# A change to a kernel

A Trainium2 kernel in raw Bass. Each change is traced through the code before it is run; then its result is given, and at the end why.

## The inputs

From the reference program:

~~~python
kernel_name = 'mk_adj_resnorm_d4_adj_r2_bdc6b2'
~~~

The reference program's inputs, by name, type and shape:

~~~text
x: float32 [128, 128, 256]
adj: float32 [128, 128]
L0_gnn_b: float32 [128]
L1_gnn_weight: float32 [256, 256]
L1_gnn_bias: float32 [256]
L2_gnn_w_qkv: float32 [256, 768]
L2_gnn_w_proj: float32 [256, 256]
L2_gnn_b_proj: float32 [256]
L2_gnn_ln_gamma: float32 [256]
L2_gnn_ln_beta: float32 [256]
L3_gnn_Wq: float32 [256, 256]
L3_gnn_bq: float32 [256]
L3_gnn_Wk: float32 [256, 256]
L3_gnn_bk: float32 [256]
L3_gnn_Wv: float32 [256, 256]
L3_gnn_bv: float32 [256]
L3_gnn_Wo: float32 [256, 256]
L3_gnn_bo: float32 [256]
~~~

## The kernel

This version passes the check below.

~~~python
from contextlib import ExitStack
import concourse.bass as bass
from concourse import mybir
F32 = mybir.dt.float32
F32R = mybir.dt.float32r
ALU = mybir.AluOpType
ACT = mybir.ActivationFunctionType
AX_X = mybir.AxisListType.X
P = 128
PAIR = 2
HEADS = 8
NEG_BIG = -1e30
FAR = 3e38
LN_EPS = 1e-5
LAG = {"L0": 0, "L1": 1, "a": 2, "a_tail": 3, "a_out": 4, "c": 5, "c_tail": 6}
LAST_LAG = 7
USES = [
    ("yT", "L1", 0), ("pv_c", "c_tail", 1), ("xT_c", "c", 0),
    ("q_c", "c", 0), ("k_c", "c", 1), ("proj_c", "c_tail", 0), ("v_c", "c", 1),
    ("h1", "L1", 0),
    ("A0", "L0", 1), ("pv_a", "a_tail", 0), ("xT_a", "a", 1),
    ("q_a", "a", 1), ("k_a", "a", 0), ("proj_a", "a_tail", 1), ("v_a", "a", 0),
]
NAMES = [u for u, _, _ in USES]
def gnn_stack_kernel(nc, x, adj, b0, w1, b1, wqkv2, wp2, bp2, gam2, bet2,
                     wq3, bq3, wk3, bk3, wv3, bv3, wo3, bo3, out):
    B, N, D = x.shape
    HD = D // HEADS
    DC = D // P
    GROUPS = B // PAIR
    SCALE = float(HD) ** -0.5
    PERIOD = 2
    HEAD_TURNS = 4
    assert N == P and HD == 32 and DC == 2 and GROUPS % PERIOD == 0
    x_v = x.rearrange("(g b) m d -> g m b d", b=PAIR)
    out_v = out.rearrange("(g b) m d -> g m b d", b=PAIR)
    with ExitStack() as ctx:
        def sb(name, shape):
            return ctx.enter_context(nc.sbuf_tensor(name, shape, F32))
        def halves(name, shape):
            return tuple(ctx.enter_context(nc.sbuf_tensor(f"{name}_{half}", shape, F32R))
                         for half in ("upper", "lower"))
        def ps(name, shape):
            return ctx.enter_context(nc.psum_tensor(name, shape, F32))
        def sem(name):
            return ctx.enter_context(nc.semaphore(name))
        ident = sb("ident", [P, P])
        adj_sb = sb("adj_sb", [P, N])
        adjT = sb("adjT", [P, N])
        w1_sb = halves("w1", [P, DC, D])
        wqkv_sb = {L: halves(f"wqkv_{L}", [P, DC, 3 * D]) for L in "ac"}
        wo_sb = {L: halves(f"wo_{L}", [P, DC, D]) for L in "ac"}
        b0_col = sb("b0_col", [P, 1])
        bq_col = sb("bq_col", [P, DC])
        bk_col = sb("bk_col", [P, DC])
        bv_col = sb("bv_col", [P, DC])
        bv_wide = sb("bv_wide", [P, DC, P])
        b1_row = sb("b1_row", [P, D])
        bp2_row = sb("bp2_row", [P, D])
        gam_row = sb("gam_row", [P, D])
        bet_row = sb("bet_row", [P, D])
        bo_row = sb("bo_row", [P, D])
        neg_half = sb("neg_half", [P, PAIR])
        ones = sb("ones", [P, P])
        bias = {"a": sb("bias_a", [P, N]), "c": sb("bias_c", [P, N])}
        x0 = sb("x0", [P, 2, PAIR, D])
        t0 = sb("t0", [P, PAIR, D])
        mx0 = sb("mx0", [P, PAIR])
        r0 = sb("r0", [P, PAIR])
        x1 = sb("x1", [P, 2, PAIR, D])
        x1b = sb("x1b", [P, PAIR, D])
        yT = halves("yT", [P, PAIR, DC, N])
        h1 = sb("h1_sb", [P, PAIR, D])
        x2 = sb("x2", [P, 2, PAIR, D])
        x2b = sb("x2b", [P, 2, PAIR, D])
        o_sb = sb("o_sb", [P, PAIR, D])
        ox = sb("ox", [P, PAIR, D])
        w_ln = sb("w_ln", [P, PAIR, D])
        h2 = sb("h2", [P, PAIR, D])
        x3 = sb("x3", [P, 2, PAIR, D])
        x3b = sb("x3b", [P, 2, PAIR, D])
        h3 = sb("h3", [P, PAIR, D])
        out_sb = sb("out_sb", [P, 2, PAIR, D])
        xin = {"a": x2, "c": x3}
        xT, qT, kT, v, nt, E, nmax, esum, rinv = ({} for _ in range(9))
        for L in "ac":
            xT[L] = halves(f"xT_{L}", [P, DC, PAIR * N])
            qT[L] = sb(f"qT_{L}_sb", [P, DC, PAIR * N])
            kT[L] = sb(f"kT_{L}_sb", [P, DC, PAIR * N])
            v[L] = sb(f"v_{L}_sb", [P, PAIR, D])
            nt[L] = sb(f"nt_{L}_sb", [P, PAIR, HEADS, N])
            E[L] = sb(f"E_{L}_sb", [P, PAIR, HEADS, N])
            nmax[L] = sb(f"nmax_{L}", [P, PAIR, HEADS])
            esum[L] = sb(f"esum_{L}", [P, PAIR, HEADS])
            rinv[L] = sb(f"rinv_{L}", [P, PAIR, HEADS])
        pT = [[sb(f"pT_sb{u}{b}", [P, 4, N]) for b in range(PAIR)] for u in range(2)]
        oT = halves("oT", [P, PAIR, DC, N])
        SPLIT = {"xT_a": xT["a"], "xT_c": xT["c"], "yT": yT, "pv_a": oT, "pv_c": oT}
        gate = sb("gate", [P, 1])
        gate_m = sb("gate_m", [P, 4])
        NORMS = ("n0", "n1", "ni", "no", "nc")
        st = {n: sb(f"st_{n}", [P, PAIR, 6]) for n in NORMS}
        mv = {n: sb(f"mv_{n}", [P, PAIR, 2]) for n in NORMS}
        ve = {n: sb(f"ve_{n}", [P, PAIR]) for n in NORMS}
        rstd = {n: sb(f"rstd_{n}", [P, PAIR]) for n in NORMS}
        S = ps("S", [P, 4, 512])
        PT = [ps(f"PT{c}", [P, 4, N]) for c in range(2)]
        GB = [ps(f"GB{k}", [P, 512]) for k in range(2)]
        s_adj = sem("adj_loaded")
        s_b0 = sem("b0_loaded")
        s_small = sem("small_constants_loaded")
        s_ident = sem("ident_made")
        s_ones = sem("ones_made")
        s_half = sem("neg_half_made")
        s_setup = sem("setup_vector")
        s_adjT = sem("adjT_done")
        s_adjTc = sem("adjT_copied")
        s_bvwo = sem("bvwo_done")
        s_ready = sem("constants_ready")
        x_loaded = [sem(f"x_loaded{p}") for p in range(2)]
        stored = [sem(f"stored{p}") for p in range(2)]
        done = {u: sem(f"{u}_done") for u in NAMES}
        drained = {u: sem(f"{u}_drained") for u in NAMES}
        upper_made = {u: sem(f"{u}_upper") for u in SPLIT}
        s_wcopied = sem("weight_upper")
        s_wsplit = sem("weight_split")
        s_whole = [sem(f"weight_loaded{n}") for n in range(7)]
        r0_made = sem("r0_made")
        mx0_made = sem("mx0_made")
        t0_made = sem("t0_made")
        x1_made = sem("x1_made")
        x1b_made = sem("x1b_made")
        x2_made = sem("x2_made")
        x2b_made = sem("x2b_made")
        ox_made = sem("ox_made")
        w_made = sem("w_made")
        h2_made = sem("h2_made")
        x3_made = sem("x3_made")
        x3b_made = sem("x3b_made")
        out_made = sem("out_made")
        xin_made = {"a": x2_made, "c": x3_made}
        s_done = {L: sem(f"scores_{L}_done") for L in "ac"}
        masked, exped, inverted, normed, pT_done, pT_copied = ({} for _ in range(6))
        for L in "ac":
            masked[L] = sem(f"masked_{L}")
            exped[L] = sem(f"exped_{L}")
            inverted[L] = sem(f"inverted_{L}")
            normed[L] = sem(f"normed_{L}")
            pT_done[L] = [sem(f"pT_{L}_done{c}") for c in range(2)]
            pT_copied[L] = [sem(f"pT_{L}_copied{c}") for c in range(2)]
        stats_made = {n: sem(f"stats_{n}") for n in NORMS}
        aggr_made = {n: sem(f"aggr_{n}") for n in NORMS}
        var_made = {n: sem(f"var_{n}") for n in NORMS}
        rstd_made = {n: sem(f"rstd_{n}") for n in NORMS}
        def runs(stage, rep):
            return 0 <= rep - LAG[stage] < GROUPS
        def engine_program(eng, body):
            for i in range(PERIOD * HEAD_TURNS):
                body(i, i)
            with eng.Fori(HEAD_TURNS, GROUPS // PERIOD) as turn:
                for p in range(PERIOD):
                    body(turn * PERIOD + p, PERIOD * HEAD_TURNS + p)
            for i in range(GROUPS, GROUPS + LAST_LAG):
                body(i, i)
        def unit_head(u, n):
            return n // 2 * 4 + 2 * u + n % 2
        def bank(use):
            return GB[USES[NAMES.index(use)][2]]
        def wait_bank(pe, use, i, rep):
            n = rep * len(USES) + NAMES.index(use)
            for m in range(n - 1, -1, -1):
                before, stage, k = USES[m % len(USES)]
                then = m // len(USES)
                if k == USES[NAMES.index(use)][2] and runs(stage, then):
                    pe.wait_ge(drained[before], i - (rep - then) - LAG[stage] + 1)
                    return
        block = ctx.enter_context(nc.Block())
        def columns(pair, n):
            return tuple(w[:, :, n * D:(n + 1) * D] for w in pair)
        def staged(tile, at, n):
            flat = tile[:, :, :, :].rearrange("p b h n -> p (b h n)")
            return flat[:, at:at + DC * n].rearrange("p (c n) -> p c n", c=DC)
        W = DC * D
        wo3_sb = staged(E["c"], W, D)
        BY_UNIT = (wo3, wp2)
        SPLIT_WEIGHTS = [
            (w1, staged(nt["c"], 0, D), w1_sb),
            (wqkv2, staged(nt["a"], 0, 3 * D), wqkv_sb["a"]),
            (wp2, staged(nt["c"], W, D), wo_sb["a"]),
            (wq3, staged(nt["c"], 2 * W, D), columns(wqkv_sb["c"], 0)),
            (wk3, staged(nt["c"], 3 * W, D), columns(wqkv_sb["c"], 1)),
            (wv3, staged(E["c"], 0, D), columns(wqkv_sb["c"], 2)),
            (wo3, wo3_sb, wo_sb["c"]),
        ]
        EVERY_WEIGHT = len(SPLIT_WEIGHTS)
        ROWS = [(b1, b1_row), (bp2, bp2_row), (gam2, gam_row), (bet2, bet_row), (bo3, bo_row)]
        N_SMALL_DMAS = 2 * DC + 2 * DC + len(ROWS)
        def whole_loaded(n):
            return 16 * DC if SPLIT_WEIGHTS[n][0] in BY_UNIT else 16
        @block.sync
        def _(sp):
            sp.dma_start(adj_sb[:, :], adj).then_inc(s_adj, 16)
            sp.dma_start(b0_col[:, :], b0.rearrange("(p o) -> p o", o=1)).then_inc(s_b0, 16)
            def load_weight(n):
                src, whole, _ = SPLIT_WEIGHTS[n]
                if src in BY_UNIT:
                    for c in range(DC):
                        sp.dma_start(whole[c * P // 2:(c + 1) * P // 2, :, :],
                                     src[c * P:(c + 1) * P, :].rearrange("(u p) n -> p u n", p=P // 2)
                                     ).then_inc(s_whole[n], 16)
                else:
                    sp.dma_start(whole, src.rearrange("(c p) n -> p c n", p=P)).then_inc(s_whole[n], 16)
            def load_small():
                for src, dst in ROWS:
                    sp.dma_start(dst[:, :],
                                 src.rearrange("(o n) -> o n", o=1).to_broadcast([P, D])).then_inc(s_small, 16)
                for c in range(DC):
                    for u in range(2):
                        sp.dma_start(bv_col[c * P // 2:(c + 1) * P // 2, u:u + 1],
                                     bv3[(2 * c + u) * P // 2:(2 * c + u + 1) * P // 2]
                                     .rearrange("(p o) -> p o", o=1)).then_inc(s_small, 16)
                for dst, src in ((bq_col, bq3), (bk_col, bk3)):
                    for c in range(DC):
                        sp.dma_start(dst[:, c:c + 1],
                                     src[c * P:(c + 1) * P].rearrange("(p o) -> p o", o=1)).then_inc(s_small, 16)
            def body(i, rep):
                p = rep % 2
                if runs("L0", rep):
                    g = i
                    if rep >= 2:
                        sp.wait_ge(t0_made, 2 * (g - 1))
                    sp.dma_start(x0[:, p, :, :], x_v[g]).then_inc(x_loaded[p], 16)
                if rep == 0:
                    load_weight(0)
                if rep == 1:
                    load_weight(1)
                    load_small()
                    for n in range(2, EVERY_WEIGHT):
                        load_weight(n)
                if 0 <= rep - LAST_LAG < GROUPS:
                    g = i - LAST_LAG
                    sp.wait_ge(out_made, 2 * (g + 1))
                    q = (rep - LAST_LAG) % 2
                    sp.dma_start(out_v[g], out_sb[:, q, :, :]).then_inc(stored[q], 16)
            engine_program(sp, body)
            for p in range(2):
                sp.wait_ge(stored[p], 16 * GROUPS // 2)
        @block.tensor
        def _(pe):
            pe.wait_ge(s_ident, 2)
            pe.wait_ge(s_adj, 16)
            pe.transpose(PT[1][:, 0, :], adj_sb[:, :], ident[:, :]).then_inc(s_adjT, 1)
            pe.wait_ge(s_adjTc, 1)
            def bias_through_projection():
                pe.wait_ge(s_setup, DC)
                pe.wait_ge(s_whole[EVERY_WEIGHT - 1], whole_loaded(EVERY_WEIGHT - 1))
                for c in range(DC):
                    last = pe.matmul(PT[0][:, 0:2, :], bv_wide[:, c, :], wo3_sb[:, c, :],
                                     start=(c == 0), stop=(c == DC - 1))
                last.then_inc(s_bvwo, 1)
            def transpose_input(L, i, rep):
                if not runs(L, rep):
                    return
                g, p = i - LAG[L], (rep - LAG[L]) % 2
                o = bank(f"xT_{L}")
                wait_bank(pe, f"xT_{L}", i, rep)
                pe.wait_ge(xin_made[L], 2 * (g + 1))
                for c in range(DC):
                    for b in range(PAIR):
                        n = c * PAIR + b
                        last = pe.transpose(o[:, n * N:(n + 1) * N], xin[L][:, p, b, c * P:(c + 1) * P],
                                            ident[:, :])
                last.then_inc(done[f"xT_{L}"], 1)
            def queries(L, i, rep):
                project_T("q", 0, L, i, rep)
            def keys(L, i, rep):
                project_T("k", 1, L, i, rep)
            def project_T(what, n, L, i, rep):
                if not runs(L, rep):
                    return
                w = columns(wqkv_sb[L], n)
                o = bank(f"{what}_{L}")
                wait_bank(pe, f"{what}_{L}", i, rep)
                g = i - LAG[L]
                pe.wait_ge(upper_made[f"xT_{L}"], g + 1)
                for m in range(DC):
                    for part, (s, x) in enumerate(((0, 0), (1, 0), (0, 1))):
                        if m == 0 and part == 2:
                            pe.wait_ge(drained[f"xT_{L}"], g + 1)
                        for c in range(DC):
                            last = pe.matmul(o[:, m * PAIR * N:(m + 1) * PAIR * N],
                                             w[s][:, c, m * P:(m + 1) * P], xT[L][x][:, c, :],
                                             start=(part == 0 and c == 0), stop=(part == 2 and c == DC - 1))
                last.then_inc(done[f"{what}_{L}"], 1)
            def rows_product(o, data, w, lower, value):
                for b in range(PAIR):
                    for part, (x, s) in enumerate(((0, 0), (0, 1), (1, 0))):
                        if b == 0 and part == 2:
                            pe.wait_ge(lower, value)
                        for c in range(DC):
                            last = pe.matmul(o[:, b * D:(b + 1) * D], data(x, b, c), w[s][:, c, :],
                                             start=(part == 0 and c == 0), stop=(part == 2 and c == DC - 1))
                return last
            def project_v(L, i, rep):
                if not runs(L, rep):
                    return
                wait_bank(pe, f"v_{L}", i, rep)
                rows_product(bank(f"v_{L}"), lambda x, b, c: xT[L][x][:, c, b * N:(b + 1) * N],
                             columns(wqkv_sb[L], 2), drained[f"xT_{L}"],
                             i - LAG[L] + 1).then_inc(done[f"v_{L}"], 1)
            def scores(L, u, b, stage, i, rep):
                if not runs(stage, rep):
                    return
                g = i - LAG[stage]
                if (u, b) == (0, 0):
                    pe.wait_ge(drained[f"q_{L}"], g + 1)
                    pe.wait_ge(drained[f"k_{L}"], g + 1)
                if b == 0:
                    M, other, back = ("a", "a_tail", 0) if L == "c" else ("c", "c", u)
                    if runs(other, rep - back):
                        pe.wait_ge(masked[M], 2 * (i - back - LAG[other]) + u + 1)
                    elif rep - LAG[stage] >= 1:
                        pe.wait_ge(masked[L], 2 * (g - 1) + u + 1)
                for c in range(DC):
                    for r in (2 * u, 2 * u + 1):
                        rows = slice(32 * r, 32 * r + 32)
                        n = (b * DC + c) * N
                        last = pe.matmul(S[:, r, n:n + N], qT[L][rows, c, b * N:(b + 1) * N],
                                         kT[L][rows, c, b * N:(b + 1) * N], start=True, stop=True)
                if b == 1:
                    last.then_inc(s_done[L], 1)
            def turn(L, u, b, i, rep):
                stage = f"{L}_tail"
                if not runs(stage, rep):
                    return
                g = i - LAG[stage]
                pe.wait_ge(normed[L], 2 * g + u + 1)
                M, back = ("c", 0) if L == "a" else ("a", 1)
                if u == 1:
                    pe.wait_ge(pT_copied[L][b], 2 * g + 1)
                elif runs(f"{M}_tail", rep - back):
                    pe.wait_ge(pT_copied[M][b], 2 * (i - back - LAG[f"{M}_tail"] + 1))
                elif rep - LAG[stage] >= 1:
                    pe.wait_ge(pT_copied[L][b], 2 * g)
                for n in range(4):
                    last = pe.transpose(PT[b][:, n, :], E[L][:, u, 4 * b + n, :], ident[:, :])
                last.then_inc(pT_done[L][b], 1)
            def values(L, u, b, i, rep):
                stage = f"{L}_tail"
                if not runs(stage, rep):
                    return
                g = i - LAG[stage]
                if (u, b) == (0, 0):
                    wait_bank(pe, f"pv_{L}", i, rep)
                    pe.wait_ge(drained[f"v_{L}"], g + 1)
                pe.wait_ge(pT_copied[L][b], 2 * g + u + 1)
                o = bank(f"pv_{L}")
                at = (b * DC + u) * N
                for n in range(4):
                    h = unit_head(u, n)
                    last = pe.matmul(o[32 * n:32 * n + 32, at:at + N], v[L][:, b, h * HD:(h + 1) * HD],
                                     pT[u][b][:, n, :], start=True, stop=True)
                if (u, b) == (1, PAIR - 1):
                    last.then_inc(done[f"pv_{L}"], 1)
            def project_out(L, i, rep):
                stage = f"{L}_tail"
                if not runs(stage, rep):
                    return
                g = i - LAG[stage]
                wait_bank(pe, f"proj_{L}", i, rep)
                pe.wait_ge(upper_made[f"pv_{L}"], g + 1)
                rows_product(bank(f"proj_{L}"), lambda x, b, c: oT[x][:, b, c, :], wo_sb[L],
                             drained[f"pv_{L}"], g + 1).then_inc(done[f"proj_{L}"], 1)
            def l1_neighbours(i, rep):
                if not runs("L1", rep):
                    return
                g, p = i - LAG["L1"], (rep - LAG["L1"]) % 2
                o = bank("yT")
                wait_bank(pe, "yT", i, rep)
                pe.wait_ge(x1_made, 2 * (g + 1))
                for b in range(PAIR):
                    for c in range(DC):
                        n = b * DC + c
                        last = pe.matmul(o[:, n * N:(n + 1) * N], x1[:, p, b, c * P:(c + 1) * P], adjT[:, :],
                                         start=True, stop=True)
                last.then_inc(done["yT"], 1)
            def l1_weight(i, rep):
                if not runs("L1", rep):
                    return
                g = i - LAG["L1"]
                wait_bank(pe, "h1", i, rep)
                pe.wait_ge(upper_made["yT"], g + 1)
                rows_product(bank("h1"), lambda x, b, c: yT[x][:, b, c, :], w1_sb,
                             drained["yT"], g + 1).then_inc(done["h1"], 1)
            def l0_product(i, rep):
                if not runs("L0", rep):
                    return
                p = rep % 2
                o = bank("A0")
                wait_bank(pe, "A0", i, rep)
                loads = (i - p) // 2 + 1 if isinstance(i, int) else None
                pe.wait_ge(x_loaded[p], 16 * loads if loads is not None else (i - p) * 8 + 16)
                pe.matmul(o[:, :], adjT[:, :], x0[:, p, :, :], start=True, stop=True).then_inc(done["A0"], 1)
            def body(i, rep):
                if rep == LAG["L1"]:
                    pe.wait_ge(s_wsplit, 1)
                if rep == LAG["a"]:
                    pe.wait_ge(s_wsplit, 2)
                    bias_through_projection()
                if rep == LAG["a_tail"]:
                    pe.wait_ge(s_ready, 1)
                for L, filler in (("c", l1_neighbours), ("a", l0_product)):
                    turn(L, 0, 0, i, rep)
                    filler(i, rep)
                    turn(L, 0, 1, i, rep)
                    values(L, 0, 0, i, rep)
                    turn(L, 1, 0, i, rep)
                    turn(L, 1, 1, i, rep)
                    values(L, 0, 1, i, rep)
                    transpose_input(L, i, rep)
                    values(L, 1, 0, i, rep)
                    M, stage = ("a", "a_tail") if L == "c" else ("c", "c")
                    values(L, 1, 1, i, rep)
                    scores(M, 1, 0, stage, i, rep)
                    scores(M, 1, 1, stage, i, rep)
                    queries(L, i, rep)
                    keys(L, i, rep)
                    project_out(L, i, rep)
                    project_v(L, i, rep)
                    if L == "c":
                        l1_weight(i, rep)
                    scores(L, 0, 0, L, i, rep)
                    scores(L, 0, 1, L, i, rep)
            engine_program(pe, body)
        @block.scalar
        def _(act):
            def split_weights(first, end):
                for n in range(first, end):
                    _, whole, dst = SPLIT_WEIGHTS[n]
                    act.wait_ge(s_whole[n], whole_loaded(n))
                    act.copy(dst[0][:, :, :], whole).then_inc(s_wcopied, 1)
            split_weights(0, 1)
            def upper_half(use, stage, i, rep):
                if not runs(stage, rep):
                    return
                g = i - LAG[stage]
                act.wait_ge(done[use], g + 1)
                dst = SPLIT[use][0]
                act.copy(dst[:, :, :] if len(dst.shape) == 3 else dst[:, :, :, :],
                         bank(use)[:, :]).then_inc(upper_made[use], 1)
            def drain_q(L, i, rep):
                if not runs(L, rep):
                    return
                g = i - LAG[L]
                o = bank(f"q_{L}")
                act.wait_ge(done[f"q_{L}"], g + 1)
                if L == "a":
                    act.mul(qT[L][:, :, :], o[:, :], SCALE).then_inc(drained["q_a"], 1)
                else:
                    for c in range(DC):
                        last = act.activation(qT[L][:, c, :], o[:, c * PAIR * N:(c + 1) * PAIR * N],
                                              ACT.Identity, scale=SCALE, bias=bq_col[:, c:c + 1])
                    last.then_inc(drained["q_c"], 1)
            def drain_v(L, i, rep):
                if not runs(L, rep):
                    return
                g = i - LAG[L]
                act.wait_ge(done[f"v_{L}"], g + 1)
                act.copy(v[L][:, :, :], bank(f"v_{L}")[:, :]).then_inc(drained[f"v_{L}"], 1)
            def exps(L, u, part, stage, i, rep):
                if not runs(stage, rep):
                    return
                g = i - LAG[stage]
                if part == 0:
                    act.wait_ge(masked[L], 2 * g + u + 1)
                    if rep - LAG[stage] >= 1:
                        for b in range(PAIR):
                            act.wait_ge(pT_done[L][b], 2 * (g - 1) + u + 1)
                        act.wait_ge(inverted[L], 2 * (g - 1) + u + 1)
                for h in range(4 * part, 4 * part + 4):
                    last = act.activation(E[L][:, u, h, :], nt[L][:, u, h, :], ACT.Exp, scale=-1.0,
                                          bias=nmax[L][:, u, h:h + 1], accum_out=esum[L][:, u, h:h + 1])
                if part == 1:
                    last.then_inc(exped[L], 1)
            def drain_pT(L, u, b, i, rep):
                stage = f"{L}_tail"
                if not runs(stage, rep):
                    return
                g = i - LAG[stage]
                act.wait_ge(pT_done[L][b], 2 * g + u + 1)
                act.copy(pT[u][b][:, :, :], PT[b][:, :, :]).then_inc(pT_copied[L][b], 1)
            def add_r0(i, rep):
                if not runs("L0", rep):
                    return
                p = rep % 2
                act.wait_ge(r0_made, i + 1)
                if rep >= 1:
                    act.wait_ge(x1_made, 2 * i)
                for b in range(PAIR):
                    act.activation(t0[:, b, :], x0[:, p, b, :], ACT.Identity,
                                   bias=r0[:, b:b + 1]).then_inc(t0_made, 1)
            def body(i, rep):
                if rep == LAG["a_tail"]:
                    act.wait_ge(s_ready, 1)
                for L in "ca":
                    drain_pT(L, 0, 0, i, rep)
                    drain_pT(L, 0, 1, i, rep)
                    if L == "c":
                        upper_half("yT", "L1", i, rep)
                    drain_pT(L, 1, 0, i, rep)
                    drain_pT(L, 1, 1, i, rep)
                    upper_half(f"xT_{L}", L, i, rep)
                    upper_half(f"pv_{L}", f"{L}_tail", i, rep)
                    if L == "a":
                        add_r0(i, rep)
                    M, stage = ("a", "a_tail") if L == "c" else ("c", "c")
                    exps(M, 0, 0, stage, i, rep)
                    drain_q(L, i, rep)
                    exps(M, 0, 1, stage, i, rep)
                    exps(M, 1, 0, stage, i, rep)
                    exps(M, 1, 1, stage, i, rep)
                    drain_v(L, i, rep)
                if rep == 0:
                    split_weights(1, 3)
                if rep == 1:
                    split_weights(3, EVERY_WEIGHT)
            engine_program(act, body)
        @block.vector
        def _(dve):
            dve.memset(neg_half[:, :], -0.5).then_inc(s_half, 1)
            dve.memset(ones[:, :], 1.0).then_inc(s_ones, 1)
            dve.wait_ge(s_adjT, 1)
            dve.tensor_copy(adjT[:, :], PT[1][:, 0, :]).then_inc(s_adjTc, 1)
            dve.wait_ge(s_b0, 16)
            def split_weights(first, end):
                for n in range(first, end):
                    _, whole, dst = SPLIT_WEIGHTS[n]
                    dve.wait_ge(s_whole[n], whole_loaded(n))
                    dve.wait_ge(s_wcopied, n + 1)
                    dve.tensor_tensor(dst[1][:, :, :], whole,
                                      dst[0][:, :, :].bitcast(F32), ALU.subtract).then_inc(s_wsplit, 1)
            def first_constants():
                dve.wait_ge(s_ones, 1)
                dve.wait_ge(s_small, 16 * N_SMALL_DMAS)
                dve.wait_ge(s_adj, 16)
                for c in range(DC):
                    dve.tensor_scalar(bv_wide[:, c, :], ones[:, :], bv_col[:, c:c + 1], None,
                                      ALU.mult).then_inc(s_setup, 1)
                dve.tensor_scalar(bias["a"][:, :], adj_sb[:, :], 0.0, NEG_BIG, ALU.is_equal,
                                  ALU.mult).then_inc(s_setup, 1)
                dve.tensor_scalar(bias["c"][:, :], adj_sb[:, :], -1.0, 1.0, ALU.mult, ALU.add).then_inc(s_setup, 1)
                dve.tensor_scalar(bq_col[:, :], bq_col[:, :], SCALE, None, ALU.mult).then_inc(s_setup, 1)
                dve.wait_ge(s_setup, DC + 3)
                dve.tensor_scalar(bias["c"][:, :], bias["c"][:, :], -1e9, None, ALU.mult).then_inc(s_setup, 1)
            def last_constants():
                dve.wait_ge(s_bvwo, 1)
                dve.tensor_tensor(bo_row[:, :], PT[0][:, 0:2, :].rearrange("p a n -> p (a n)"), bo_row[:, :],
                                  ALU.add).then_inc(s_setup, 1)
                dve.wait_ge(s_setup, DC + 5)
                dve.wait_ge(s_wsplit, EVERY_WEIGHT)
                dve.memset(gate[:, :], 0.0).then_inc(s_ready, 1)
                dve.wait_ge(s_ready, 1)
            def statistics(norm, src, g):
                for b in range(PAIR):
                    dve.bn_stats(st[norm][:, b, :], src[:, b, :]).then_inc(stats_made[norm], 1)
                dve.wait_ge(stats_made[norm], 2 * (g + 1))
                dve.memset(gate[:, :], 0.0)
                for b in range(PAIR):
                    dve.bn_aggr(mv[norm][:, b, :], st[norm][:, b, :]).then_inc(aggr_made[norm], 1)
                dve.wait_ge(aggr_made[norm], 2 * (g + 1))
                dve.tensor_scalar(ve[norm][:, :], mv[norm][:, :, 1], LN_EPS, None,
                                  ALU.add).then_inc(var_made[norm], 1)
            def normalise(norm, dst, src, g, made):
                dve.wait_ge(rstd_made[norm], g + 1)
                for b in range(PAIR):
                    dve.tensor_scalar(dst[:, b, :], src[:, b, :], mv[norm][:, b, 0:1], rstd[norm][:, b:b + 1],
                                      ALU.subtract, ALU.mult).then_inc(made, 1)
            def lower_half(use, stage, i, rep):
                if not runs(stage, rep):
                    return
                g = i - LAG[stage]
                dve.wait_ge(upper_made[use], g + 1)
                upper, lower = SPLIT[use]
                every = (slice(None),) * len(upper.shape)
                dve.tensor_tensor(lower[every], bank(use)[:, :], upper[every].bitcast(F32),
                                  ALU.subtract).then_inc(drained[use], 1)
            def drain_k(L, i, rep):
                if not runs(L, rep):
                    return
                g = i - LAG[L]
                o = bank(f"k_{L}")
                dve.wait_ge(done[f"k_{L}"], g + 1)
                if L == "a":
                    dve.tensor_copy(kT[L][:, :, :], o[:, :]).then_inc(drained["k_a"], 1)
                else:
                    for c in range(DC):
                        last = dve.tensor_scalar(kT[L][:, c, :], o[:, c * PAIR * N:(c + 1) * PAIR * N],
                                                 bk_col[:, c:c + 1], None, ALU.add)
                    last.then_inc(drained["k_c"], 1)
            def mask(L, u, stage, i, rep):
                if not runs(stage, rep):
                    return
                g = i - LAG[stage]
                dve.wait_ge(s_done[L], 2 * g + u + 1)
                if rep - LAG[stage] >= 1:
                    dve.wait_ge(exped[L], 2 * (g - 1) + u + 1)
                column = "ac".index(L) * 2 + u
                dve.memset(gate_m[:, column:column + 1], 0.0)
                for n in range(HEADS):
                    b, c, r = n // 4, n // 2 % 2, 2 * u + n % 2
                    at = (b * DC + c) * N
                    last = dve.tensor_tensor_reduce(nt[L][:, u, n, :], S[:, r, at:at + N], bias[L][:, :],
                                                    -1.0, FAR, ALU.add, ALU.min, nmax[L][:, u, n:n + 1])
                last.then_inc(masked[L], 1)
            def invert(L, b, stage, i, rep):
                if not runs(stage, rep):
                    return
                g = i - LAG[stage]
                dve.wait_ge(exped[L], 2 * g + b + 1)
                if rep - LAG[stage] >= 1:
                    dve.wait_ge(normed[L], 2 * (g - 1) + b + 1)
                dve.reciprocal(rinv[L][:, b, :], esum[L][:, b, :]).then_inc(inverted[L], 1)
            def l3_residual(i, rep):
                if not runs("c_tail", rep):
                    return
                g, p = i - LAG["c_tail"], (rep - LAG["c_tail"]) % 2
                dve.wait_ge(done["proj_c"], g + 1)
                dve.wait_ge(x3b_made, g + 1)
                if rep - LAG["c_tail"] >= 1:
                    dve.wait_ge(out_made, 2 * g)
                dve.tensor_tensor(h3[:, :, :], bank("proj_c")[:, :], x3b[:, p, :, :],
                                  ALU.add).then_inc(drained["proj_c"], 1)
            def l3_statistics(i, rep):
                if not runs("c_tail", rep):
                    return
                g = i - LAG["c_tail"]
                dve.wait_ge(drained["proj_c"], g + 1)
                statistics("nc", h3, g)
            def l3_out(i, rep):
                if not runs("c_tail", rep):
                    return
                g, p = i - LAG["c_tail"], (rep - LAG["c_tail"]) % 2
                if rep - LAG["c_tail"] >= 2:
                    dve.wait_ge(stored[p], (g - p) * 8)
                normalise("nc", out_sb[:, p, :, :], h3, g, out_made)
            def l1_residual(i, rep):
                if not runs("L1", rep):
                    return
                g = i - LAG["L1"]
                dve.wait_ge(done["h1"], g + 1)
                dve.wait_ge(x1b_made, g + 1)
                if rep - LAG["L1"] >= 1:
                    dve.wait_ge(x2_made, 2 * g)
                dve.tensor_tensor(h1[:, :, :], bank("h1")[:, :], x1b[:, :, :],
                                  ALU.add).then_inc(drained["h1"], 1)
            def l1_statistics(i, rep):
                if not runs("L1", rep):
                    return
                g = i - LAG["L1"]
                dve.wait_ge(drained["h1"], g + 1)
                statistics("n1", h1, g)
            def l1_out(i, rep):
                if not runs("L1", rep):
                    return
                g, p = i - LAG["L1"], (rep - LAG["L1"]) % 2
                if rep - LAG["L1"] >= 2:
                    dve.wait_ge(done["xT_a"], g - 1)
                    dve.wait_ge(x2b_made, g - 1)
                normalise("n1", x2[:, p, :, :], h1, g, x2_made)
            def l0_max(i, rep):
                if not runs("L0", rep):
                    return
                dve.wait_ge(done["A0"], i + 1)
                if rep >= 1:
                    dve.wait_ge(r0_made, i)
                dve.tensor_reduce(mx0[:, :], bank("A0")[:, :].rearrange("p (b n) -> p b n", b=PAIR),
                                  AX_X, ALU.max).then_inc(drained["A0"], 1)
                dve.wait_ge(drained["A0"], i + 1)
                if rep >= 1:
                    dve.wait_ge(t0_made, 2 * i)
                dve.tensor_scalar(r0[:, :], mx0[:, :], b0_col[:, 0:1], 0.0, ALU.add,
                                  ALU.max).then_inc(r0_made, 1)
            def l0_statistics(i, rep):
                if not runs("L0", rep):
                    return
                dve.wait_ge(t0_made, 2 * (i + 1))
                statistics("n0", t0, i)
            def l0_out(i, rep):
                if not runs("L0", rep):
                    return
                p = rep % 2
                if rep >= 2:
                    dve.wait_ge(done["yT"], i - 1)
                    dve.wait_ge(x1b_made, i - 1)
                normalise("n0", x1[:, p, :, :], t0, i, x1_made)
            def l2_bias(i, rep):
                if not runs("a_tail", rep):
                    return
                g = i - LAG["a_tail"]
                dve.wait_ge(done["proj_a"], g + 1)
                if rep - LAG["a_tail"] >= 1:
                    dve.wait_ge(w_made, 2 * g)
                    dve.wait_ge(ox_made, g)
                dve.tensor_tensor(o_sb[:, :, :],
                                  bank("proj_a")[:, :].rearrange("p (b n) -> p b n", b=PAIR),
                                  bp2_row[:, :].unsqueeze(1).to_broadcast([P, PAIR, D]),
                                  ALU.add).then_inc(drained["proj_a"], 1)
            def inner_statistics(i, rep):
                if not runs("a_tail", rep):
                    return
                g = i - LAG["a_tail"]
                dve.wait_ge(drained["proj_a"], g + 1)
                statistics("ni", o_sb, g)
            def l2_scale(i, rep):
                if not runs("a_tail", rep):
                    return
                g = i - LAG["a_tail"]
                dve.wait_ge(aggr_made["ni"], 2 * (g + 1))
                if rep - LAG["a_tail"] >= 1:
                    dve.wait_ge(h2_made, 2 * g)
                for b in range(PAIR):
                    dve.scalar_tensor_tensor(out=w_ln[:, b, :], in0=o_sb[:, b, :], scalar=mv["ni"][:, b, 0:1],
                                             in1=gam_row[:, :], op0=ALU.subtract,
                                             op1=ALU.mult).then_inc(w_made, 1)
            def l2_sum(i, rep):
                if not runs("a_out", rep):
                    return
                g = i - LAG["a_out"]
                dve.wait_ge(w_made, 2 * (g + 1))
                dve.wait_ge(rstd_made["ni"], g + 1)
                dve.wait_ge(ox_made, g + 1)
                if rep - LAG["a_out"] >= 1:
                    dve.wait_ge(x3_made, 2 * g)
                for b in range(PAIR):
                    dve.scalar_tensor_tensor(out=h2[:, b, :], in0=w_ln[:, b, :], scalar=rstd["ni"][:, b:b + 1],
                                             in1=ox[:, b, :], op0=ALU.mult, op1=ALU.add).then_inc(h2_made, 1)
            def outer_statistics(i, rep):
                if not runs("a_out", rep):
                    return
                g = i - LAG["a_out"]
                dve.wait_ge(h2_made, 2 * (g + 1))
                statistics("no", h2, g)
            def l2_out(i, rep):
                if not runs("a_out", rep):
                    return
                g, p = i - LAG["a_out"], (rep - LAG["a_out"]) % 2
                if rep - LAG["a_out"] >= 2:
                    dve.wait_ge(done["xT_c"], g - 1)
                    dve.wait_ge(x3b_made, g - 1)
                normalise("no", x3[:, p, :, :], h2, g, x3_made)
            def body(i, rep):
                lower_half("yT", "L1", i, rep)
                mask("a", 0, "a_tail", i, rep)
                lower_half("xT_c", "c", i, rep)
                lower_half("pv_c", "c_tail", i, rep)
                mask("a", 1, "a_tail", i, rep)
                l2_sum(i, rep)
                drain_k("c", i, rep)
                invert("a", 0, "a_tail", i, rep)
                l3_residual(i, rep)
                outer_statistics(i, rep)
                l1_residual(i, rep)
                invert("a", 1, "a_tail", i, rep)
                l1_statistics(i, rep)
                l3_statistics(i, rep)
                l1_out(i, rep)
                l0_max(i, rep)
                mask("c", 0, "c", i, rep)
                lower_half("xT_a", "a", i, rep)
                lower_half("pv_a", "a_tail", i, rep)
                l0_statistics(i, rep)
                mask("c", 1, "c", i, rep)
                drain_k("a", i, rep)
                l2_out(i, rep)
                invert("c", 0, "c", i, rep)
                l0_out(i, rep)
                l2_bias(i, rep)
                l3_out(i, rep)
                invert("c", 1, "c", i, rep)
                inner_statistics(i, rep)
                l2_scale(i, rep)
                if rep == 0:
                    split_weights(0, 2)
                if rep == 1:
                    first_constants()
                    split_weights(2, EVERY_WEIGHT)
                if rep == 2:
                    last_constants()
            engine_program(dve, body)
        @block.gpsimd
        def _(pool):
            pool.memset(ident[:, :], 0.0).then_inc(s_ident, 1)
            pool.wait_ge(s_ident, 1)
            pool.affine_select(out=ident[:, :], in_=ident[:, :], compare_op=ALU.not_equal, fill=1.0,
                               base=0, pattern=[[-1, P]], channel_multiplier=1).then_inc(s_ident, 1)
            pool.wait_ge(s_half, 1)
            def normalise(L, b, stage, i, rep):
                if not runs(stage, rep):
                    return
                pool.wait_ge(inverted[L], 2 * (i - LAG[stage]) + b + 1)
                pool.tensor_tensor(E[L][:, b, :, :], E[L][:, b, :, :],
                                   rinv[L][:, b, :].unsqueeze(2).to_broadcast([P, HEADS, N]),
                                   ALU.mult).then_inc(normed[L], 1)
            def add_row(dst, src, row):
                return pool.tensor_tensor(dst, src, row[:, :].unsqueeze(1).to_broadcast([P, PAIR, D]), ALU.add)
            def power(norm, stage, i, rep):
                if not runs(stage, rep):
                    return
                g = i - LAG[stage]
                pool.wait_ge(var_made[norm], g + 1)
                pool.tensor_tensor(rstd[norm][:, :], ve[norm][:, :], neg_half[:, :],
                                   ALU.pow).then_inc(rstd_made[norm], 1)
            def add_b1(i, rep):
                if not runs("L1", rep):
                    return
                g, p = i - LAG["L1"], (rep - LAG["L1"]) % 2
                pool.wait_ge(x1_made, 2 * (g + 1))
                if rep - LAG["L1"] >= 1:
                    pool.wait_ge(drained["h1"], g)
                add_row(x1b[:, :, :], x1[:, p, :, :], b1_row).then_inc(x1b_made, 1)
            def add_beta(i, rep):
                if not runs("a", rep):
                    return
                g, p = i - LAG["a"], (rep - LAG["a"]) % 2
                pool.wait_ge(x2_made, 2 * (g + 1))
                if rep - LAG["a"] >= 2:
                    pool.wait_ge(ox_made, g - 1)
                add_row(x2b[:, p, :, :], x2[:, p, :, :], bet_row).then_inc(x2b_made, 1)
            def add_bo(i, rep):
                if not runs("a_out", rep):
                    return
                g, p = i - LAG["a_out"], (rep - LAG["a_out"]) % 2
                pool.wait_ge(x3_made, 2 * (g + 1))
                if rep - LAG["a_out"] >= 2:
                    pool.wait_ge(drained["proj_c"], g - 1)
                add_row(x3b[:, p, :, :], x3[:, p, :, :], bo_row).then_inc(x3b_made, 1)
            def add_o(i, rep):
                if not runs("a_out", rep):
                    return
                g, p = i - LAG["a_out"], (rep - LAG["a_out"]) % 2
                pool.wait_ge(drained["proj_a"], g + 1)
                pool.wait_ge(x2b_made, g + 1)
                if rep - LAG["a_out"] >= 1:
                    pool.wait_ge(h2_made, 2 * g)
                pool.tensor_tensor(ox[:, :, :], o_sb[:, :, :], x2b[:, p, :, :], ALU.add).then_inc(ox_made, 1)
            def body(i, rep):
                if rep == LAG["L1"]:
                    pool.wait_ge(s_small, 16 * N_SMALL_DMAS)
                if rep == LAG["a_tail"]:
                    pool.wait_ge(s_ready, 1)
                power("ni", "a_out", i, rep)
                add_o(i, rep)
                add_b1(i, rep)
                normalise("a", 0, "a_tail", i, rep)
                power("no", "a_out", i, rep)
                normalise("a", 1, "a_tail", i, rep)
                power("n1", "L1", i, rep)
                power("nc", "c_tail", i, rep)
                add_beta(i, rep)
                power("n0", "L0", i, rep)
                normalise("c", 0, "c", i, rep)
                add_bo(i, rep)
                normalise("c", 1, "c", i, rep)
            engine_program(pool, body)
_INS = ['x', 'adj', 'L0_gnn_b', 'L1_gnn_weight', 'L1_gnn_bias', 'L2_gnn_w_qkv', 'L2_gnn_w_proj',
        'L2_gnn_b_proj', 'L2_gnn_ln_gamma', 'L2_gnn_ln_beta', 'L3_gnn_Wq', 'L3_gnn_bq', 'L3_gnn_Wk',
        'L3_gnn_bk', 'L3_gnn_Wv', 'L3_gnn_bv', 'L3_gnn_Wo', 'L3_gnn_bo']
def kernel(**inputs):
    import numpy as _np
    import concourse.bacc as _bacc
    from concourse import mybir as _mybir
    from concourse.bass_utils import run_bass_kernel_spmd as _run
    nc = _bacc.Bacc("TRN2", target_bir_lowering=False, num_devices=1)
    arrays, args = {}, []
    for name in _INS:
        a = _np.ascontiguousarray(inputs[name])
        arrays[f"in_{name}_dram"] = a
        args.append(nc.dram_tensor(f"in_{name}_dram", a.shape, _mybir.dt.from_np(a.dtype), kind="ExternalInput").ap())
    shape = inputs['x'].shape
    args.append(nc.dram_tensor("out_0_dram", shape, _mybir.dt.float32, kind="ExternalOutput").ap())
    gnn_stack_kernel(nc, *args)
    r = _run(nc, [arrays], core_ids=[0])
    return r.results[0]["out_0_dram"]
~~~

## The check

Each version is built for the chip and then run in the instruction-level simulator with its race detector on. The run must end, and the outputs must be finite and agree with the reference within bounds. A version can fail by a data race, a semaphore race, a deadlock, NaN or inf, wrong values, a read of memory that it has not written, or a refusal by the build. The simulator fills memory that was never written with NaN and refuses most reads of bytes that still belong to an earlier tile.

## Change 1, to the kernel above

~~~diff
--- before.py
+++ after.py
@@ -47,6 +47,7 @@
         ident = sb("ident", [P, P])
         adj_sb = sb("adj_sb", [P, N])
         adjT = sb("adjT", [P, N])
+        adjT_h = halves("adjT", [P, N])
         w1_sb = halves("w1", [P, DC, D])
         wqkv_sb = {L: halves(f"wqkv_{L}", [P, DC, 3 * D]) for L in "ac"}
         wo_sb = {L: halves(f"wo_{L}", [P, DC, D]) for L in "ac"}
@@ -64,6 +65,7 @@
         ones = sb("ones", [P, P])
         bias = {"a": sb("bias_a", [P, N]), "c": sb("bias_c", [P, N])}
         x0 = sb("x0", [P, 2, PAIR, D])
+        x0_h = halves("x0", [P, PAIR, D])
         t0 = sb("t0", [P, PAIR, D])
         mx0 = sb("mx0", [P, PAIR])
         r0 = sb("r0", [P, PAIR])
@@ -125,6 +127,8 @@
         s_wcopied = sem("weight_upper")
         s_wsplit = sem("weight_split")
         s_whole = [sem(f"weight_loaded{n}") for n in range(7)]
+        x0_upper = sem("x0_upper_made")
+        x0_split = sem("x0_split")
         r0_made = sem("r0_made")
         mx0_made = sem("mx0_made")
         t0_made = sem("t0_made")
@@ -229,6 +233,7 @@
                     g = i
                     if rep >= 2:
                         sp.wait_ge(t0_made, 2 * (g - 1))
+                        sp.wait_ge(x0_split, g - 1)
                     sp.dma_start(x0[:, p, :, :], x_v[g]).then_inc(x_loaded[p], 16)
                 if rep == 0:
                     load_weight(0)
@@ -250,7 +255,7 @@
             pe.wait_ge(s_ident, 2)
             pe.wait_ge(s_adj, 16)
             pe.transpose(PT[1][:, 0, :], adj_sb[:, :], ident[:, :]).then_inc(s_adjT, 1)
-            pe.wait_ge(s_adjTc, 1)
+            pe.wait_ge(s_adjTc, 3)
             def bias_through_projection():
                 pe.wait_ge(s_setup, DC)
                 pe.wait_ge(s_whole[EVERY_WEIGHT - 1], whole_loaded(EVERY_WEIGHT - 1))
@@ -395,12 +400,12 @@
             def l0_product(i, rep):
                 if not runs("L0", rep):
                     return
-                p = rep % 2
-                o = bank("A0")
                 wait_bank(pe, "A0", i, rep)
-                loads = (i - p) // 2 + 1 if isinstance(i, int) else None
-                pe.wait_ge(x_loaded[p], 16 * loads if loads is not None else (i - p) * 8 + 16)
-                pe.matmul(o[:, :], adjT[:, :], x0[:, p, :, :], start=True, stop=True).then_inc(done["A0"], 1)
+                pe.wait_ge(x0_split, i + 1)
+                for part, (a, x) in enumerate(((0, 0), (0, 1), (1, 0))):
+                    last = pe.matmul(bank("A0")[:, :], adjT_h[a][:, :], x0_h[x][:, :, :],
+                                     start=(part == 0), stop=(part == 2))
+                last.then_inc(done["A0"], 1)
             def body(i, rep):
                 if rep == LAG["L1"]:
                     pe.wait_ge(s_wsplit, 1)
@@ -411,8 +416,11 @@
                     pe.wait_ge(s_ready, 1)
                 for L, filler in (("c", l1_neighbours), ("a", l0_product)):
                     turn(L, 0, 0, i, rep)
-                    filler(i, rep)
+                    if L == "a":
+                        filler(i, rep)
                     turn(L, 0, 1, i, rep)
+                    if L == "c":
+                        filler(i, rep)
                     values(L, 0, 0, i, rep)
                     turn(L, 1, 0, i, rep)
                     turn(L, 1, 1, i, rep)
@@ -531,6 +539,11 @@
             dve.memset(ones[:, :], 1.0).then_inc(s_ones, 1)
             dve.wait_ge(s_adjT, 1)
             dve.tensor_copy(adjT[:, :], PT[1][:, 0, :]).then_inc(s_adjTc, 1)
+            dve.wait_ge(s_adjTc, 1)
+            dve.tensor_copy(adjT_h[0][:, :], adjT[:, :]).then_inc(s_adjTc, 1)
+            dve.wait_ge(s_adjTc, 2)
+            dve.tensor_tensor(adjT_h[1][:, :], adjT[:, :], adjT_h[0][:, :].bitcast(F32),
+                              ALU.subtract).then_inc(s_adjTc, 1)
             dve.wait_ge(s_b0, 16)
             def split_weights(first, end):
                 for n in range(first, end):
@@ -763,8 +776,8 @@
                 invert("a", 1, "a_tail", i, rep)
                 l1_statistics(i, rep)
                 l3_statistics(i, rep)
+                l0_max(i, rep)
                 l1_out(i, rep)
-                l0_max(i, rep)
                 mask("c", 0, "c", i, rep)
                 lower_half("xT_a", "a", i, rep)
                 lower_half("pv_a", "a_tail", i, rep)
@@ -794,6 +807,7 @@
             pool.affine_select(out=ident[:, :], in_=ident[:, :], compare_op=ALU.not_equal, fill=1.0,
                                base=0, pattern=[[-1, P]], channel_multiplier=1).then_inc(s_ident, 1)
             pool.wait_ge(s_half, 1)
+            pool.wait_ge(s_ones, 1)
             def normalise(L, b, stage, i, rep):
                 if not runs(stage, rep):
                     return
@@ -810,6 +824,20 @@
                 pool.wait_ge(var_made[norm], g + 1)
                 pool.tensor_tensor(rstd[norm][:, :], ve[norm][:, :], neg_half[:, :],
                                    ALU.pow).then_inc(rstd_made[norm], 1)
+            def split_x0(i, rep):
+                if not runs("L0", rep):
+                    return
+                p = rep % 2
+                loads = (i - p) // 2 + 1 if isinstance(i, int) else None
+                pool.wait_ge(x_loaded[p], 16 * loads if loads is not None else (i - p) * 8 + 16)
+                if rep >= 1:
+                    pool.wait_ge(done["A0"], i)
+                pool.tensor_tensor(x0_h[0][:, :, :].rearrange("p b (c n) -> p (b c) n", c=DC),
+                                   x0[:, p, :, :].rearrange("p b (c n) -> p (b c) n", c=DC),
+                                   ones[:, :].unsqueeze(1).to_broadcast([P, PAIR * DC, P]), ALU.mult).then_inc(x0_upper, 1)
+                pool.wait_ge(x0_upper, i + 1)
+                pool.tensor_tensor(x0_h[1][:, :, :], x0[:, p, :, :], x0_h[0][:, :, :].bitcast(F32),
+                                   ALU.subtract).then_inc(x0_split, 1)
             def add_b1(i, rep):
                 if not runs("L1", rep):
                     return
@@ -851,6 +879,8 @@
                 power("ni", "a_out", i, rep)
                 add_o(i, rep)
                 add_b1(i, rep)
+                add_bo(i, rep)
+                split_x0(i, rep)
                 normalise("a", 0, "a_tail", i, rep)
                 power("no", "a_out", i, rep)
                 normalise("a", 1, "a_tail", i, rep)
@@ -859,7 +889,6 @@
                 add_beta(i, rep)
                 power("n0", "L0", i, rep)
                 normalise("c", 0, "c", i, rep)
-                add_bo(i, rep)
                 normalise("c", 1, "c", i, rep)
             engine_program(pool, body)
 _INS = ['x', 'adj', 'L0_gnn_b', 'L1_gnn_weight', 'L1_gnn_bias', 'L2_gnn_w_qkv', 'L2_gnn_w_proj',
~~~

### Trace

1. The hunks in order.
   - `adjT_h = halves("adjT", [P, N])`: two F32R tensors, `adjT_upper` and `adjT_lower`, 512 B per partition each.
   - `x0_h = halves("x0", [P, PAIR, D])`: two F32R tensors, 2048 B per partition each.
   - New semaphores `x0_upper` and `x0_split`.
   - SP adds `sp.wait_ge(x0_split, g - 1)` before reloading an `x0` slot.
   - PE raises its `s_adjTc` wait from 1 to 3.
   - `l0_product` becomes three accumulating matmuls into `bank("A0")`, which is GB[1].
   - The PE filler for "c" moves after `turn(L, 0, 1)`.
   - DVE makes the two adjacency halves at start, each incrementing `s_adjTc`.
   - DVE runs `l0_max` before `l1_out`.
   - Pool waits on `s_ones`, gains `split_x0`, and moves `add_bo` from after `normalise("c", 0)` to before `normalise("a", 0)`.

2. Space and names. The growth is 1024 + 4096 = 5120 B. The large tensors sum roughly as follows: weights 36864, ident/adjacency 1536, rows and biases 7680, activations from `x0` to `out_sb` 49152, the two attention sets 53248, `pT` and `oT` 12288. That is 160768 B plus under 2 KiB of small columns, about 159 KiB before and 164 KiB after. The Trainium skill's SBUF page gives about 208 KiB usable. Names carry suffixes `_upper` and `_lower`, so `adjT` and `x0` do not collide. The semaphores come to about 112, under the 256 on the core, of which some are reserved.

3. Adjacency halves. `adjT` is written with `s_adjTc` to 1, then `dve.wait_ge(s_adjTc, 1)` precedes the copy into `adjT_h[0]`, then `wait_ge(s_adjTc, 2)` precedes the subtraction. Is the same-engine read protected? Both waits follow the completion increment, so yes. PE waits for 3, covering all three writes. No other increment touches `s_adjTc`. Closed.

4. `split_x0`, reps 0, 1 and a loop trip. At i = 0, p = 0 it waits `x_loaded[0]` 16, writes the upper half, waits `x0_upper` 1, writes the lower half, and sets `x0_split` to 1. At i = 1 it first waits `done["A0"]` 1, so the single `x0_h` buffer is not overwritten under the matmuls; only the third matmul increments, and the PE page states that matmuls complete in program order. In the loop at an even i = 8 the count is 8*8+16 = 80 = 16*5, the fifth load of slot 0. Operands are SBUF on Pool, no PSUM. `ones` is ordered by `pool.wait_ge(s_ones, 1)`. Closed.

5. Slot reuse of `x0`. SP at g = 2 waits `t0_made` 2 and `x0_split` 1. Group 0's split had read slot 0 by then, and `add_r0` too. PE no longer reads `x0`. Closed.

6. PSUM group. Parts (0,0), (0,1), (1,0) have `start` only on the first and `stop` on the last, over the full 512 fp32 bank. `wait_bank` still guards GB[1]; at a steady rep the earlier use is `v_c`, drained by ACT. Both operands are F32R. The lost product of lower by lower is small. Closed.

7. `l0_max` before `l1_out`. It needs `done["A0"]`, thus `x0_split`, thus Pool reaching `split_x0`. Before it in the Pool body stand `power("ni")`, `add_o`, `add_b1` and now `add_bo`. `add_b1` waits `x1_made` 2*(g+1) with g = i-1, met by the preceding trip's `l0_out`. PE ahead of `l0_product` needs `normed["a"]` for the preceding trip, and `scores` for "a", whose masks run earlier in the DVE body. Nothing there needs `l1_out` of the same trip. This move closes by itself.

8. The PE filler move. `l1_neighbours` now follows `turn("c", 0, 1)`, which waits `normed["c"]` and `pT_copied`. ACT's body has `drain_pT(L, 0, 0)` and `(0, 1)` before `upper_half("yT")`, so ACT's order agrees with PE's. DVE's `lower_half("yT")` comes first in its body and only waits longer; the turn of "c" needs `inverted["c"]` from the preceding trip. Closed.

9. `add_bo` moved. Its stage is `a_out`, lag 4, so its first run is rep 4, g = 0. It does `pool.wait_ge(x3_made, 2 * (g + 1))`, value 2. Who increments `x3_made`? Only `l2_out`, through `normalise("no", x3[:, p, :, :], h2, g, x3_made)`, also `a_out`, so also rep 4 with g = 0; no earlier rep supplies it.
   `l2_out` begins with `dve.wait_ge(rstd_made[norm], g + 1)`, that is `rstd_made["no"]` at 1. Who increments that? Only Pool's `power("no", "a_out", i, rep)`, with g = i - 4 = 0 at rep 4.

10. Where does that `power` stand in the new Pool body? The order is `power("ni")`, `add_o`, `add_b1`, `add_bo`, `split_x0`, `normalise("a", 0)`, `power("no")`. At rep 4 `add_bo` waits ahead of `power("no")` in the one Pool stream. Does an earlier rep raise `rstd_made["no"]`? `runs("a_out", 3)` is 0 <= -1, false. So the count is 0.
    A wait instruction holds the queue: the PSUM page calls the GpSimdE queue strict FIFO, and the later `power` cannot be reached past the wait. The cycle is Pool `add_bo` waiting `x3_made` >= 2, DVE `l2_out` waiting `rstd_made["no"]` >= 1, and Pool `power("no")` behind `add_bo`. In the earlier order `add_bo` came after `power("no")`, so no such cycle existed.

11. Could DVE even get to `l2_out` at rep 4? It may stall sooner: `l0_max` at rep 4 waits `done["A0"]` 5, needing `x0_split` 5, which sits behind `add_bo` in Pool too. `invert("a", ...)` and earlier work proceed, yet DVE stalls at `l0_max`, before `l2_out`. Either way no increment of `x3_made` occurs. SP, PE and ACT then run dry against these counters.

12. Weighing. The adjacency and x0 splits, their reuse and the bank are ordered, and no racing access or illegal operand appears in reps 0 to 3. The moved `add_bo` is a certain cycle on every schedule at rep 4, with nothing to break it. The forecast is a run that halts there without ending.

Verdict before the run: it deadlocks (chance of passing: 2 in 100).

### Result

The version deadlocked.

~~~text
DeadlockException: Deadlock detected!
simulate(): machine quiescent with 12 timeline(s) still parked — deadlock:
  Core 0: PL waits for DVE, DVE waits for PE, PE waits for PL.
  The program has branches, so an instruction said to be still to come may never run.
  Core 0: PL is stuck at I-5828 (TensorTensor, kernel.py:819): x3_made (Sem171) is 0 and must be >= 2. DVE I-4355 (TensorScalarPtr, kernel.py:589) would add 1, but comes 16 instructions after I-4329, where DVE is stuck; 19 more instructions would add to it.
  Core 0: DVE is stuck at I-4329 (EventSemaphore, just before kernel.py:689): A0_done (Sem123) is 4 and must be >= 5. PE I-489 (Matmult, kernel.py:406) would add 1, but comes 8 instructions after I-480, where PE is stuck; 5 more instructions would add to it.
  Core 0: PE is stuck at I-480 (EventSemaphore, just before kernel.py:351): nor
~~~

## Trying a fix

Steps 9 to 11 found this: Pool's moved `add_bo` is stuck at `x3_made` 0 against 2, and DVE at `A0_done` 4 against 5, in `l0_max` as step 11 allows. `add_bo` must stand behind every `power` that DVE needs before `l2_out`; its old place does.

~~~diff
--- before.py
+++ after.py
@@ -880,5 +880,4 @@
                 add_o(i, rep)
                 add_b1(i, rep)
-                add_bo(i, rep)
                 split_x0(i, rep)
                 normalise("a", 0, "a_tail", i, rep)
@@ -890,4 +889,5 @@
                 power("n0", "L0", i, rep)
                 normalise("c", 0, "c", i, rep)
+                add_bo(i, rep)
                 normalise("c", 1, "c", i, rep)
             engine_program(pool, body)
~~~

`split_x0` then follows only waits met by the preceding trip or by the load. `normalise("a", ...)`, `power("no")` and `power("n1")` precede `add_bo`, so DVE reaches `l2_out`. The early `l0_max` needs PE past `turn("a", 0, 0)`, which needs no later DVE work. The remaining risk is in what the deadlock hid: steady-state ordering of the single `x0_h` buffer, and values from the Pool rounding into F32R. Both look sound; no space is added. Chance of passing: 88 in 100.

The patched version passed the check.

The run confirms that the simulator ends with values in bounds; the patched version was not run on a chip. The patch cures the fault and adds no extra wait. It gives up only the early place of `add_bo`. The rule that `add_bo` must stand behind every `power` that DVE needs before `l2_out` holds only while its stage is `a_out`; for the same reason it must also stand behind `split_x0` and the two `normalise("a", ...)` calls. The other place to mend is that stage, since at lag 5 it could stay early and still precede `l3_residual` at lag 6.

## Why change 1 failed

The deciding rule comes from the code and the message: an in-order queue cannot pass a wait whose supplier depends, through other engines, on that queue's own later instructions. Before the change `add_bo` stood after all of Pool's work that `l2_out` of the same trip needs. A chip would hang too, since GpSimdE's queue is strict FIFO by the PSUM page; not run.

The trace in hindsight. The forecast was right. Steps 9 and 10 decided it, and step 11 correctly allowed for DVE's stall at `l0_max`.

Step 7 is false in "needs `normed["a"]` for the preceding trip". `turn("a", ...)` and `normalise("a", ..., "a_tail", ...)` share lag 3, so it is the same trip: at rep 4, g = 1, `turn("a", 0, 0)` waits for 3. That is likely PE's edge in the reported cycle, though the cut message does not name it. Steps 10 and 11 named `rstd_made["no"]` and `x0_split` instead, which are also blocked behind `add_bo`. Also false in step 7 is "Nothing there needs `l1_out` of the same trip": the moved `add_bo`, which the step lists ahead of `split_x0`, waits for `x3_made` from the same trip's `l2_out`, and that stands after `l1_out` in the DVE body.

The patched version keeps the splits, the `l0_max` move and the filler move, so its pass bears out the closings of steps 3 to 8 on those in the simulator, together and not one by one.

To carry over. When an instruction with a wait is moved earlier in an in-order engine body, check at its first active trip, and at a steady one, whether the supplier of the awaited count depends, through other engines, on anything now behind it; if so, either keep it behind that work or let its lag grow by a trip as well, where its buffers and its readers allow that.
